# A change to a kernel

A Trainium2 kernel in raw Bass. Each change is traced through the code before it is run; then its result is given, and at the end why.

## The inputs

From the reference program:

~~~python
kernel_name = 'mk_decoder_postln_d1_seqx_r2_952c42'
~~~

The reference program's inputs, by name, type and shape:

~~~text
x: float32 [16, 512, 512]
ctx_1024: float32 [16, 512, 512]
L0_attn_Wqkv: float32 [1536, 512]
L0_attn_Wout: float32 [512, 512]
L0_attn_Wgate: float32 [512, 512]
L0_attn_bgate: float32 [512]
L0_attn_decay_param: float32 [16]
L0_ffn_w_gate: float32 [1536, 512]
L0_ffn_w_up: float32 [1536, 512]
L0_ffn_w_down: float32 [512, 1536]
~~~

## The kernel

This version passes the check below. Parts that the changes do not touch are left out, as marked.

~~~python
import math
import numpy as np
import concourse.bass as bass
from concourse import mybir
from contextlib import ExitStack
F32 = mybir.dt.float32
F32R = mybir.dt.float32r
I16 = mybir.dt.int16
U16 = mybir.dt.uint16
ALU = mybir.AluOpType
ACT = mybir.ActivationFunctionType
AX = mybir.AxisListType
P = 128
NB, T, HID = 16, 512, 512
NH = 16
INNER = 1536
KC = HID // P
TT = T // P
MT = INNER // P
# ... lines 20 to 25 left out
QMAX16 = 32767.0
# ... lines 27 to 35 left out
def wait(eng, sem, value):
    if isinstance(value, int) and value <= 0:
        return
    eng.wait_ge(sem, value)
# ... lines 40 to 51 left out
def prepare_weights(nc, w_attn, w_ffn, w_ffn_t, wah, wal):
    NA = 5
    AR = 3
    with ExitStack() as ctx:
        used = []
        ctx.callback(lambda: (nc.clear_and_free_semaphores(used), nc.all_engine_barrier()))
        def sb(name, shape, dt=F32):
            return ctx.enter_context(nc.sbuf_tensor(name, shape, dt))
        def sem(name):
            return phase_semaphore(nc, used, name)
# ... lines 62 to 70 left out
        turned = [ctx.enter_context(nc.psum_tensor(f"w_turned{i}", [P, WG, T], F32)) for i in range(2)]
        wa_in = [sem(f"wa_in{i}") for i in range(AR)]
        raw_in = [sem(f"w_raw_in{i}") for i in range(2)]
        stored = [sem(f"w_stored{i}") for i in range(2)]
# ... lines 75 to 143 left out
                def quantize(g, u):
                    dve.wait_ge(ratio_ready, g + 1)
                    dve.tensor_scalar(w_int[:, u], w_int[:, u], MAGIC, -MAGIC, ALU.add, ALU.add).then_inc(int_ready, 1)
                    dve.wait_ge(int_ready, g + 1)
                    wait(dve, turned_ready, g - 1)
                    dve.tensor_tensor(blocks(w_deq[:, u]), blocks(w_int[:, u]), per_block(blk_scale[:, u]),
                                      ALU.mult).then_inc(deq_ready, 1)
# ... lines 151 to 169 left out
                def turn(g, u):
                    pe.wait_ge(deq_ready, g + 1)
                    wait(pe, copied, g - 1)
                    for m in range(WG):
                        for k in range(KC):
                            mm = pe.transpose(turned[u][:, m, k * P:(k + 1) * P], w_deq[:, u, m, k * P:(k + 1) * P], ident[:])
                    mm.then_inc(turned_ready, 1)
# ... lines 177 to 207 left out
        def sb(name, shape, dt=F32):
            return ctx.enter_context(nc.sbuf_tensor(name, shape, dt))
        def sem(name):
            return phase_semaphore(nc, used, name)
# ... lines 212 to 269 left out
        oh_ready, ol_ready, diff_ready = sem("oh_ready"), sem("ol_ready"), sem("diff_ready")
        gate_ready, tanh_ready, gated, mixed = sem("gate_ready"), sem("tanh_ready"), sem("gated"), sem("mixed")
# ... lines 272 to 612 left out
                def product(out, stat, mov, between=None):
                    n = len(stat)
                    for k in range(n):
                        (sh, sl_), (mh, ml) = stat[k], mov[k]
                        pe.matmul(out, sh, mh, start=(k == 0), stop=False)
                        pe.matmul(out, sh, ml, start=False, stop=False)
                        if between:
                            between(k)
                        mm = pe.matmul(out, sl_, mh, start=False, stop=(k == n - 1))
                    return mm
# ... lines 623 to 717 left out
NCH = NB * 3
CH = 4 * T
QUICK = 2
GM = 4
NG = MT // GM
NS = 2 * NB
# ... lines 724 to 729 left out
def ffn_phase(nc, x2_dram, w_ffn_t, q_dram, up_dram, gate_dram, gs_dram, amax_x2, out):
    SILU_SURE = 0.28
    with ExitStack() as ctx:
        used = []
        ctx.callback(lambda: (nc.clear_and_free_semaphores(used), nc.all_engine_barrier()))
        def sb(name, shape, dt=F32):
            return ctx.enter_context(nc.sbuf_tensor(name, shape, dt))
        def sem(name):
            return phase_semaphore(nc, used, name)
# ... lines 739 to 741 left out
        raw = sb("ff_raw", [P, 3, CH])
        group = sb("ff_group", [P, 3, CH])
        q16 = sb("ff_q16", [P, 2, KC, T], I16)
        hi = sb("ff_hi", [P, 2, KC, T], F32R)
        lo = sb("ff_lo", [P, 2, KC, T], F32R)
# ... lines 747 to 759 stand in the diff
        packed_all = sb("ff_packed_all", [P, 1 + NCH * GM])
        scales = sb("ff_scales", [P, 12])
        gmag = sb("ff_gmag", [P, 1])
        top16 = sb("ff_top16", [P, 2], I16)
# ... lines 764 to 766 left out
        amax_o = sb("ff_amax_o", [P, 1])
        part_max = sb("ff_part_max", [P, 1])
        tmp = sb("ff_tmp", [P, 8])
        best = sb("ff_best", [P, 8])
        best_at = sb("ff_best_at", [P, 8], mybir.dt.uint32)
        go_through = sb("ff_go_through", [P, 1], mybir.dt.int32)
# ... lines 773 to 776 left out
        var_eps = sb("ff_var_eps", [P, TT])
# ... lines 778 to 783 stand in the diff
        s_x, inv_x, s_u, inv_u, s_g, inv_g, s_gs, inv_gs, gs_factor, s_o, inv_o, o_factor = (
# ... lines 785 to 791 left out
        stored = [sem(f"ff_stored{i}") for i in range(3)]
        gs_stored = [sem(f"ff_gs_stored{i}") for i in range(3)]
        consts, amax_all, scale_ready, tick_done = sem("ff_consts"), sem("ff_amax_all"), sem("ff_scale_ready"), sem("ff_tick_done")
        turned, q_ready, hi_ready, lo_ready = sem("ff_turned"), sem("ff_q_ready"), sem("ff_hi_ready"), sem("ff_lo_ready")
        out_ready, evacuated = sem("ff_out_ready"), sem("ff_evacuated")
# ... lines 797 to 804 stand in the diff
            sem("ff_a_in"), sem("ff_a_g16"), sem("ff_a_sig"), sem("ff_a_sr"), sem("ff_a_gs"), sem("ff_a_max"),
            sem("ff_a_taken"), sem("ff_gs_max_part"), sem("ff_gs_reduced"), sem("ff_gs_again"))
        b_in, b_g16, b_u16, b_sig, b_sr, b_gs, b_prod, b_max, b_taken, b_stored = (
            sem("ff_b_in"), sem("ff_b_g16"), sem("ff_b_u16"), sem("ff_b_sig"), sem("ff_b_sr"), sem("ff_b_gs"),
            sem("ff_b_prod"), sem("ff_b_max"), sem("ff_b_taken"), sem("ff_b_stored"))
        d_up_in = [sem(f"ff_d_up_in{i}") for i in range(3)]
        d_gs_in = [sem(f"ff_d_gs_in{i}") for i in range(3)]
        d_x2_in = [sem(f"ff_d_x2_in{i}") for i in range(2)]
        d_stored = [sem(f"ff_d_stored{i}") for i in range(2)]
        up16_ready, o_known, o16_ready, oh_ready, ol_ready = (
            sem("ff_up16_ready"), sem("ff_o_known"), sem("ff_o16_ready"), sem("ff_oh_ready"), sem("ff_ol_ready"))
# ... lines 816 to 825 left out
        with nc.Block() as block:
            @block.sync
            def _(sp):
# ... lines 829 to 831 left out
                def load_weights(i):
                    wait(sp, wl_ready, i - 1)
                    at = (NG + i, i - NG, i)[i // NG]
                    sp.dma_start(w_stage[:, i % 2], w_ffn_t[at]).then_inc(w_in[i % 2], 16)
                def store_q(b, par):
                    sp.wait_ge(q_ready, KC * (b + 1))
                    sp.dma_start(q_dram[:, b], q16[:, par]).then_inc(q_stored[par], 16)
# ... lines 839 to 842 left out
                def gate_step(b, par, ahead, loads=True):
                    for g in range(NG):
                        sp.wait_ge(evacuated, GM * (NG * b + g + 1))
                        sp.dma_start(gate_dram[NG * b + g], group[:, g]).then_inc(stored[g], 16)
                        if g == 1 and ahead:
                            store_q(b + 1, 1 - par)
                            if loads:
                                load_x2(b + 2, par)
                def load_gate(b, g):
                    sp.dma_start(raw[:, g], gate_dram[NG * b + g]).then_inc(raw_in[g], 16)
                def up_step(b, par, ahead):
                    if ahead:
                        load_q(b + 1, 1 - par, 16 * (NB // 2))
                    for g in range(NG):
                        t = NG * b + g
                        if ahead:
                            sp.wait_ge(sr_ready, t + 1)
                            load_gate(b + 1, g)
                        sp.wait_ge(gs_ready, t + 1)
# ... lines 862 to 874 stand in the diff
                    for u in range(2):
                        gate_step(2 * i + 1 + u, (1 + u) % 2, True)
                gate_step(NB - 3, 1, True)
                gate_step(NB - 2, 0, True, False)
# ... lines 879 to 888 left out
                load_weights(7)
# ... lines 890 to 892 left out
                up_step(NB - 1, 1, False)
# ... lines 894 to 906 stand in the diff
                    with sp.Fori(0, NCH - 1) as t:
                        sp.wait_ge(a_gs, t + 1)
                        sp.dma_start(group[:, 0], gate_dram[t + 1]).then_inc(a_in, 16)
                    sp.wait_ge(gs_again, 1)
                    sp.dma_start(group[:, 0], gate_dram[0]).then_inc(b_in, 16)
                    sp.dma_start(group[:, 1], up_dram[0]).then_inc(b_in, 16)
                    with sp.Fori(0, NCH - 1) as t:
                        sp.wait_ge(b_gs, t + 1)
                        sp.dma_start(gs_chunks[t], gs16[:, 0]).then_inc(b_stored, 16)
                        sp.wait_ge(b_taken, t + 2)
                        sp.dma_start(group[:, 0], gate_dram[t + 1]).then_inc(b_in, 16)
                        sp.dma_start(group[:, 1], up_dram[t + 1]).then_inc(b_in, 16)
                    sp.wait_ge(b_gs, NCH)
# ... lines 920 to 935 stand in the diff
                sp.wait_ge(o_reduced, 1)
                def down_loads(b, par, k, ahead):
                    if k is not None:
                        sp.wait_ge(d_stored[par], 16 * k)
                    sp.dma_start(x2_res[:, par], x2_dram[b]).then_inc(d_x2_in[par], 16)
                    if ahead:
                        for g in range(NG):
# ... lines 943 to 949 stand in the diff
                with sp.Fori(1, NB // 2 - 1) as i:
# ... lines 951 to 957 left out
            def _(pool):
# ... lines 959 to 982 left out
                with pool.Fori(0, (NB - 2) // 2) as i:
# ... lines 984 to 990 stand in the diff
                    pool.wait_ge(gs_max_part, 1)
# ... lines 992 to 1003 stand in the diff
                    pool.wait_ge(ve_ready, b + 1)
# ... lines 1005 to 1013 stand in the diff
                    for u in range(2):
                        for g in range(NG):
                            round_up(2 * i + u, u, g)
# ... lines 1017 to 1021 left out
            def _(act):
                def weights_high(i):
                    act.wait_ge(w_in[i % 2], 16 * (i // 2 + 1))
# ... lines 1025 to 1036 stand in the diff
                    act.wait_ge(q_in[par], 16 * (b // 2 + 1) if isinstance(b, int) else 16 * ((b - par) >> 1) + 16)
                    for c in range(KC):
                        act.activation(hi[:, par, c], q16[:, par, c], ACT.Copy).then_inc(hi_ready, 1)
                def evacuate(s, par, g, tiles):
                    for m in tiles:
                        n = MT * s + GM * g + m
                        act.wait_ge(out_ready, n + 1)
                        act.activation(group[:, g, m * T:(m + 1) * T], out_ps[(GM * g + m) % 6][:], ACT.Copy,
                                       scale=s_x).then_inc(evacuated, 1)
                def gate_step(b, par, ahead, first=False):
                    for g in range(NG):
# ... lines 1048 to 1058 stand in the diff
                    if not (first and g < 2):
                        act.wait_ge(gs_ready, t - 1)
                    act.activation(g16[:, (NG * par + g) % 2], raw[:, g], ACT.Copy, scale=inv_g).then_inc(g16_ready, 1)
                def gate_chunk_sigmoid(b, par, g):
# ... lines 1063 to 1111 stand in the diff
                gate_chunk_sigmoid(0, 0, 0)
# ... lines 1113 to 1118 left out
                with act.If(every > 0):
# ... lines 1120 to 1127 left out
                    with act.Fori(0, NCH) as t:
                        act.wait_ge(b_in, 32 * t + 32)
                        act.activation(g16[:, 1], group[:, 1], ACT.Copy, scale=inv_u).then_inc(b_u16, 1)
# ... lines 1131 to 1137 stand in the diff
                    for j in range(TT):
                        cols = slice(j * HID, (j + 1) * HID)
                        act.activation(x2_res[:, par, cols], x2_res[:, par, cols], ACT.Identity, scale=rstd[:, j:j + 1],
# ... lines 1141 to 1149 stand in the diff
                    act.activation(flat(hi[:, sl]), o16[:, sl].bitcast(I16), ACT.Copy).then_inc(oh_ready, 1)
# ... lines 1151 to 1164 left out
            def _(dve):
                def weights_low(i):
                    dve.wait_ge(wh_ready, i + 1)
                    dve.tensor_tensor(group_of(wl, i), w_stage[:, i % 2], group_of(wh, i).bitcast(F32),
                                      ALU.subtract).then_inc(wl_ready, 1)
                def low(s, par):
                    for c in range(KC):
                        dve.wait_ge(hi_ready, KC * s + c + 1)
                        dve.tensor_tensor(lo[:, par, c], q16[:, par, c], hi[:, par, c].bitcast(F32),
                                          ALU.subtract).then_inc(lo_ready, 1)
# ... lines 1175 to 1220 stand in the diff
                    for u in range(2):
                        gate_step(2 * i + 1 + u, (1 + u) % 2, True)
                gate_step(NB - 1, 1, False)
# ... lines 1224 to 1230 stand in the diff
                dve.wait_ge(sc, 1)
                n = quantizer(dve, s_g, inv_g, gmag[:], sc, 1)
                dve.tensor_scalar(top16[:, 0:1], gate_top_all[:, 0:1], inv_g, 0.0, ALU.mult, ALU.add).then_inc(top_ready, 1)
                dve.tensor_scalar(tmp[:, 3:4], s_g, SIG_STEP, None, ALU.mult).then_inc(sc, 1)
# ... lines 1235 to 1239 left out
                dve.wait_ge(sc, 4)
                dve.tensor_tensor(tmp[:, 4:5], amax_gs[:], tmp[:, 3:4], ALU.mult).then_inc(sc, 1)
                dve.wait_ge(sc, 5)
# ... lines 1243 to 1271 stand in the diff
                    with dve.Fori(0, NCH) as t:
# ... lines 1273 to 1282 stand in the diff
                    dve.tensor_copy(part_max[:], amax_gs[:]).then_inc(gs_max_part, 1)
                    dve.wait_ge(gs_reduced, 1)
                    dve.tensor_tensor(tmp[:, 4:5], tmp[:, 3:4], amax_gs[:], ALU.mult).then_inc(sc, 1)
                    dve.wait_ge(sc, 16)
# ... lines 1287 to 1291 left out
                    def product_again(t):
                        dve.wait_ge(b_sig, t + 1)
                        dve.tensor_scalar(sr16[:, 0], group[:, 0], 65536.0, 0.0, ALU.mult, ALU.add).then_inc(b_sr, 1)
                        dve.wait_ge(b_sr, t + 1)
                        wait(dve, b_stored, 16 * t)
# ... lines 1297 to 1305 stand in the diff
                    product_again(0)
# ... lines 1307 to 1319 stand in the diff
                dve.tensor_tensor(tmp[:, 1:2], tmp[:, 0:1], amax_o[:], ALU.mult).then_inc(o_known, 1)
                dve.wait_ge(o_known, 2)
                quantizer(dve, s_o, inv_o, tmp[:, 1:2], o_known, 2)
                dve.tensor_tensor(o_factor, tmp[:, 0:1], inv_o, ALU.mult).then_inc(o_known, 1)
                dve.wait_ge(o_known, 5)
                def product(b, par, g):
                    t = NG * b + g
# ... lines 1327 to 1338 stand in the diff
                    dve.wait_ge(d_x2_in[par], 16 * (k + 1))
                    for j in range(TT):
                        n = TT * b + j + 1
                        cols = slice(j * HID, (j + 1) * HID)
# ... lines 1343 to 1350 left out
                def norm_bias(b):
                    dve.wait_ge(rstd_ready, b + 1)
# ... lines 1353 to 1359 stand in the diff
                    ol_chunk(b, par, 1)
                    if k is not None:
                        sums(b - 1, 1 - par, k)
# ... lines 1363 to 1369 stand in the diff
                down_step(3, 1, 1)
# ... lines 1371 to 1374 left out
                down_step(NB - 1, 1, NB // 2 - 1, ahead=False)
                norm_bias(NB - 2)
                sums(NB - 1, 1, NB // 2 - 1)
                norm_bias(NB - 1)
# ... lines 1379 to 1390 stand in the diff
                    if not (first and m < 6):
                        pe.wait_ge(evacuated, MT * s + m - 5)
                    for k in range(KC):
# ... lines 1394 to 1396 left out
                        mm = pe.matmul(o, wl[:, m, k], hi[:, par, k], start=False, stop=(k == KC - 1))
                    mm.then_inc(out_ready, 1)
                def step(s, par, turn_next=False, weights=None, first=False):
                    pe.wait_ge(lo_ready, KC * (s + 1))
                    for m in range(MT):
# ... lines 1402 to 1412 stand in the diff
                    for u in range(2):
# ... lines 1414 to 1420 left out
                        step(2 * i + u, u)
# ... lines 1422 to 1431 stand in the diff
                                mh, ml = (w[:, g * KC:(g + 1) * KC, k] for w in (wh, wl))
                                pe.matmul(o, hi[:, sl, k, rows], mh, start=(g == 0 and k == 0), stop=False)
                                pe.matmul(o, hi[:, sl, k, rows], ml, start=False, stop=False)
                                mm = pe.matmul(o, lo[:, sl, k, rows], mh, start=False, stop=(g == NG - 1 and k == KC - 1))
# ... lines 1436 to 1449 left out
    up_dram = scratch("up_products", (NCH, P, CH))
# ... lines 1451 to 1483 left out
    rows = r.results[0]["out_rows"]
    return np.ascontiguousarray(rows.transpose(0, 2, 1, 3)).reshape(NB, T, HID)
~~~

## The check

Each version is built for the chip and then run in the instruction-level simulator with its race detector on. The run must end, and the outputs must be finite and agree with the reference within bounds. A version can fail by a data race, a semaphore race, a deadlock, NaN or inf, wrong values, a read of memory that it has not written, or a refusal by the build. The simulator fills memory that was never written with NaN and refuses most reads of bytes that still belong to an earlier tile. The race detector takes semaphore waits and drains, with what follows from them, as order. Queue order serves between TensorE's matmuls and transposes, except in the row-tile case below; on another engine it does not order a compute instruction's write after an earlier compute instruction's read, whatever the distance. It also counts as data races, when nothing orders them, two engines on one PSUM bank and 32-partition quadrant, reads included; two matmuls from different row tiles of one tiling mode into one bank and quadrant; and two Pool instructions in which different Q7 cores both read or both write the same 16 partitions, the cores being counted from each operand's start partition. A wait on an engine's compute instruction covers its earlier compute instructions. Most reads of SBUF or PSUM bytes last written under another tensor's name are refused, padding included.

## Change 1, to the kernel above

~~~diff
--- before.py
+++ after.py
@@ -747,13 +747,14 @@
         g16 = sb("ff_g16", [P, 2, CH], I16)
         sr16 = sb("ff_sr16", [P, 2, CH], U16)
         gs16 = sb("ff_gs16", [P, 3, CH], I16)
-        prod = sb("ff_prod", [P, 2, CH])
+        up_abs = sb("ff_up_abs", [P, 2, CH])
         cand_g = sb("ff_cand_g", [P, QUICK, T], I16)
         cand_u = sb("ff_cand_u", [P, QUICK, T], I16)
+        cand_up = sb("ff_cand_up", [P, QUICK, T])
+        cells = sb("ff_cells", [P, 2, GM])
         ident = sb("ff_ident", [P, P])
         gate_max = sb("ff_gate_max", [P, 2, NCH])
-        up_max = sb("ff_up_max", [P, NCH])
-        cell_max = sb("ff_cell_max", [P, NCH * GM])
+        up_max = sb("ff_up_max", [P, NCH + GM - 1])
         gate_top = sb("ff_gate_top", [P, 2])
         gate_top_all = sb("ff_gate_top_all", [P, 2])
         packed = sb("ff_packed", [P, 1 + NCH * GM])
@@ -778,6 +779,7 @@
         rstd = sb("ff_rstd", [P, TT])
         nmr = sb("ff_nmr", [P, TT])
         x2 = raw
+        cell_max = packed[:, 1:]
         up16, o16, x2_res = g16, sr16, group
         banks = [ctx.enter_context(nc.psum_tensor(f"ff_ps{i}", [P, T], F32)) for i in range(8)]
         turn_ps, out_ps = banks[0:2], banks[2:8]
@@ -797,8 +799,10 @@
         gate_max_ready, gate_top_ready, gate_top_known = sem("ff_gate_max_ready"), sem("ff_gate_top_ready"), sem("ff_gate_top_known")
         top_ready, top_sig_ready, gs_known = sem("ff_top_ready"), sem("ff_top_sig_ready"), sem("ff_gs_known")
         g16_ready, sig_ready, sr_ready, gs_ready = sem("ff_g16_ready"), sem("ff_sig_ready"), sem("ff_sr_ready"), sem("ff_gs_ready")
-        up_max_ready, prod_ready, cell_ready = sem("ff_up_max_ready"), sem("ff_prod_ready"), sem("ff_cell_ready")
+        up_max_ready, abs_ready, search_ready, cell_ready = (
+            sem("ff_up_max_ready"), sem("ff_abs_ready"), sem("ff_search_ready"), sem("ff_cell_ready"))
         sc, packed_ready, all_ready, decided = sem("ff_sc"), sem("ff_packed_ready"), sem("ff_all_ready"), sem("ff_decided")
+        cells_known, amax_o_clear = sem("ff_cells_known"), sem("ff_amax_o_clear")
         cand_in, cand_ready, cand_prod, o_max_part, o_reduced = (
             sem("ff_cand_in"), sem("ff_cand_ready"), sem("ff_cand_prod"), sem("ff_o_max_part"), sem("ff_o_reduced"))
         a_in, a_g16, a_sig, a_sr, a_gs, a_max, a_taken, gs_max_part, gs_reduced, gs_again = (
@@ -862,13 +866,15 @@
                         sp.dma_start(gs_dram[b, g], gs16[:, g]).then_inc(gs_stored[g], 16)
                         sp.wait_ge(evacuated, GM * (NG * (NB + b) + g + 1))
                         sp.dma_start(up_dram[t], group[:, g]).then_inc(stored[g], 16)
+                        if not ahead and g == 1:
+                            load_weights(2 * NG + 2)
                 load_x2(0, 0)
                 load_weights(0)
                 load_weights(1)
                 load_x2(1, 1)
-                store_q(0, 0)
                 load_weights(2)
                 load_weights(3)
+                store_q(0, 0)
                 load_weights(4)
                 gate_step(0, 0, True)
                 with sp.Fori(0, (NB - 2) // 2 - 1) as i:
@@ -894,13 +900,20 @@
                 for g in range(NG):
                     sp.wait_ge(sr_ready, NCH - NG + g + 1)
                     sp.dma_start(raw[:, g], up_dram[g]).then_inc(d_up_in[g], 16)
-                load_weights(8)
                 for g in range(NG):
                     sp.wait_ge(gs_stored[g], 16 * NB)
                     sp.wait_ge(stored[g], 16 * NS)
                 gs_chunks = gs_dram.rearrange("b g p c -> (b g) p c")
                 def load_gs(b, g):
                     sp.dma_start(gs16[:, g], gs_dram[b, g]).then_inc(d_gs_in[g], 16)
+                sp.wait_ge(cells_known, 1)
+                places = [sp.value_load(best_at[0:1, n:n + 1], min_val=0, max_val=NCH * GM - 1) for n in range(QUICK)]
+                for n in range(QUICK):
+                    chunk = nc.s_assert_within(places[n] >> 2, 0, NCH - 1, skip_runtime_bounds_check_because=(
+                        "a cell below NCH * GM shifted by two is below NCH"))
+                    cols = bass.ds((places[n] & 3) * T, T)
+                    sp.dma_start(cand_up[:, n], up_dram[chunk, :, cols]).then_inc(cand_in, 16)
+                    sp.dma_start(cand_g[:, n], gs_chunks[chunk, :, cols]).then_inc(cand_in, 16)
                 every = all_needed(sp)
                 with sp.If(every > 0):
                     sp.dma_start(group[:, 0], gate_dram[0]).then_inc(a_in, 16)
@@ -920,16 +933,10 @@
                     sp.dma_start(gs_chunks[NCH - 1], gs16[:, 0]).then_inc(b_stored, 16)
                     sp.wait_ge(b_stored, 16 * NCH)
                     sp.wait_ge(b_taken, NCH + 1)
+                    sp.wait_ge(cand_in, 32 * QUICK)
                     for g in range(NG):
                         load_gs(0, g)
                 with sp.Else():
-                    cells = [sp.value_load(best_at[0:1, n:n + 1], min_val=0, max_val=NCH * GM - 1) for n in range(QUICK)]
-                    for n in range(QUICK):
-                        chunk = nc.s_assert_within(cells[n] >> 2, 0, NCH - 1, skip_runtime_bounds_check_because=(
-                            "a cell below NCH * GM shifted by two is below NCH"))
-                        cols = bass.ds((cells[n] & 3) * T, T)
-                        sp.dma_start(cand_g[:, n], gs_chunks[chunk, :, cols]).then_inc(cand_in, 16)
-                        sp.dma_start(prod[:, 0, n * T:(n + 1) * T], up_dram[chunk, :, cols]).then_inc(cand_in, 16)
                     sp.wait_ge(cell_ready, NCH)
                     for g in range(NG):
                         load_gs(0, g)
@@ -943,7 +950,7 @@
                             t = NG * b + g
                             sp.wait_ge(up16_ready, t + 1)
                             sp.dma_start(raw[:, g], up_dram[t + NG]).then_inc(d_up_in[g], 16)
-                            sp.wait_ge(o16_ready, t + 1)
+                            sp.wait_ge(o16_ready, t + TT)
                             load_gs(b + 1, g)
                 down_loads(0, 0, None, True)
                 down_loads(1, 1, None, True)
@@ -984,7 +991,8 @@
                     for u in range(2):
                         up_step(2 * i + 1 + u, (1 + u) % 2, True)
                 up_step(NB - 1, 1, False)
-                pool.wait_ge(packed_ready, 2)
+                pool.wait_ge(packed_ready, 1)
+                pool.wait_ge(cell_ready, NCH)
                 pool.partition_all_reduce(packed_all[:], packed[:], P, bass.bass_isa.ReduceOp.max).then_inc(all_ready, 1)
                 every = all_needed(pool)
                 with pool.If(every > 0):
@@ -992,12 +1000,11 @@
                     pool.partition_all_reduce(amax_gs[:], amax_gs[:], P, bass.bass_isa.ReduceOp.max).then_inc(gs_reduced, 1)
                 with pool.Else():
                     pool.memset(part_max[:], 0.0).then_inc(gs_reduced, 1)
-                def round_up(b, par, g, first=False):
+                def round_up(b, par, g):
                     t = NG * b + g
                     pool.wait_ge(d_up_in[g], 16 * (b + 1))
-                    if not (first and g < 2):
-                        pool.wait_ge(o16_ready, t - 1)
-                    pool.wait_ge(tick_done, NCH + t)
+                    pool.wait_ge(o16_ready, t + TT - 2)
+                    pool.wait_ge(tick_done, NCH + t - 2)
                     pool.tensor_tensor(tick[:], mhalf[:, 0:1], mhalf[:, 0:1], ALU.mult).then_inc(tick_done, 1)
                     pool.tensor_scalar(up16[:, (NG * par + g) % 2], raw[:, g], inv_u, 0.0, ALU.mult, ALU.add).then_inc(up16_ready, 1)
                 def root(b):
@@ -1005,9 +1012,8 @@
                     pool.tensor_tensor(rstd[:], var_eps[:], mhalf[:], ALU.pow).then_inc(rstd_ready, 1)
                 pool.wait_ge(o_max_part, 1)
                 pool.partition_all_reduce(amax_o[:], amax_o[:], P, bass.bass_isa.ReduceOp.max).then_inc(o_reduced, 1)
-                round_up(0, 0, 0, True)
-                round_up(0, 0, 1, True)
-                round_up(0, 0, 2, True)
+                pool.wait_ge(up16_ready, 2)
+                round_up(0, 0, 2)
                 for g in range(NG):
                     round_up(1, 1, g)
                 with pool.Fori(1, NB // 2) as i:
@@ -1025,12 +1031,12 @@
                     if i >= NG:
                         act.wait_ge(out_ready, MT * (NB * (i // NG) - 1) + GM * (i % NG + 1))
                     act.activation(group_of(wh, i), w_stage[:, i % 2], ACT.Copy).then_inc(wh_ready, 1)
-                def quantize(b, par):
-                    for c in range(KC):
+                def quantize(b, par, tiles, turn_to=turn_ps):
+                    for c in tiles:
                         act.wait_ge(turned, KC * b + c + 1)
                         if c == 0 and not (isinstance(b, int) and b < 2):
                             act.wait_ge(q_stored[par], 16 * (b // 2) if isinstance(b, int) else 16 * ((b - par) >> 1))
-                        act.activation(q16[:, par, c], turn_ps[c % 2][:], ACT.Copy, scale=inv_x).then_inc(q_ready, 1)
+                        act.activation(q16[:, par, c], turn_to[c % len(turn_to)][:], ACT.Copy, scale=inv_x).then_inc(q_ready, 1)
                         act.wait_ge(q_ready, KC * b + c + 1)
                         act.activation(hi[:, par, c], q16[:, par, c], ACT.Copy).then_inc(hi_ready, 1)
                 def high(b, par):
@@ -1048,11 +1054,14 @@
                         if not first:
                             act.wait_ge(stored[g], 16 * b)
                             act.wait_ge(gate_max_ready, 2 * (NG * (b - 1) + g) + 2)
-                        evacuate(b, par, g, range(GM))
-                        if first and g < NG - 1:
-                            weights_high(g + 1)
+                        evacuate(b, par, g, (0, 1))
                         if g == 1 and ahead:
-                            quantize(b + 1, 1 - par)
+                            quantize(b + 1, 1 - par, (2, 3))
+                        evacuate(b, par, g, (2, 3))
+                        if g == 0 and ahead:
+                            quantize(b + 1, 1 - par, (0, 1))
+                        if not ahead:
+                            weights_high(NG + g)
                 def gate_chunk_16(b, par, g, first=False):
                     t = NG * b + g
                     act.wait_ge(raw_in[g], 16 * (b + 1))
@@ -1063,49 +1072,49 @@
                     t = NG * b + g
                     act.wait_ge(g16_ready, t + 1)
                     act.activation(raw[:, g], g16[:, (NG * par + g) % 2], ACT.Sigmoid, scale=s_g).then_inc(sig_ready, 1)
+                def magnitude(t, par, g, cols=slice(0, CH)):
+                    act.activation(up_abs[:, (NG * par + g) % 2, cols], group[:, g, cols], ACT.Abs).then_inc(abs_ready, 1)
                 def up_step(b, par, ahead, first=False):
                     for g in range(NG):
+                        t = NG * b + g
                         nb, npar, ng = (b, par, g + 1) if g < NG - 1 else (b + 1, 1 - par, 0)
-                        more = g < NG - 1 or ahead
                         act.wait_ge(stored[g], 16 * (NB + b))
                         if first:
                             act.wait_ge(gate_max_ready, 2 * (NG * (NB - 1) + g) + 2)
                         else:
-                            act.wait_ge(up_max_ready, NG * (b - 1) + g + 1)
-                            act.wait_ge(prod_ready, NG * (b - 1) + g + 1)
-                        evacuate(NB + b, par, g, (0, 1))
-                        if more:
+                            act.wait_ge(up_max_ready, t - 2)
+                        if g == NG - 1 and not ahead:
+                            act.wait_ge(search_ready, GM * (t - 1))
+                            for m in range(GM):
+                                evacuate(NB + b, par, g, (m,))
+                                act.wait_ge(evacuated, GM * (NG * (NB + b) + g) + m + 1)
+                                magnitude(t, par, g, slice(m * T, (m + 1) * T))
+                        else:
+                            evacuate(NB + b, par, g, (0, 1))
                             gate_chunk_16(nb, npar, ng, first and ng > 0)
-                        evacuate(NB + b, par, g, (2,))
-                        if more:
+                            evacuate(NB + b, par, g, (2,))
                             gate_chunk_sigmoid(nb, npar, ng)
-                        evacuate(NB + b, par, g, (3,))
-                        if first and g < NG - 1:
-                            weights_high(NG + g + 1)
+                            evacuate(NB + b, par, g, (3,))
+                            act.wait_ge(evacuated, GM * (NG * (NB + b) + g + 1))
+                            wait(act, search_ready, GM * (t - 1))
+                            magnitude(t, par, g)
+                        if g == 0 and ahead:
+                            high(b + 1, 1 - par)
                         if not ahead:
                             weights_high(2 * NG + g)
-                        if g == 1 and ahead:
-                            high(b + 1, 1 - par)
                 weights_high(0)
+                weights_high(1)
                 act.wait_ge(scale_ready, 2)
-                quantize(0, 0)
+                quantize(0, 0, range(KC), banks[0:KC])
+                weights_high(2)
                 gate_step(0, 0, True, True)
                 gate_step(1, 1, True)
                 with act.Fori(1, (NB - 2) // 2) as i:
                     for u in range(2):
                         gate_step(2 * i + u, u, True)
                 gate_step(NB - 2, 0, True)
-                act.wait_ge(stored[0], 16 * (NB - 1))
-                act.wait_ge(gate_max_ready, 2 * (NG * (NB - 2)) + 2)
-                evacuate(NB - 1, 1, 0, range(GM))
-                weights_high(NG)
-                act.wait_ge(stored[1], 16 * (NB - 1))
-                act.wait_ge(gate_max_ready, 2 * (NG * (NB - 2) + 1) + 2)
-                evacuate(NB - 1, 1, 1, range(GM))
+                gate_step(NB - 1, 1, False)
                 high(0, 0)
-                act.wait_ge(stored[2], 16 * (NB - 1))
-                act.wait_ge(gate_max_ready, 2 * (NG * (NB - 2) + 2) + 2)
-                evacuate(NB - 1, 1, 2, range(GM))
                 act.wait_ge(top_ready, 1)
                 act.activation(top_sig[:], top16[:, 0:1], ACT.Sigmoid, scale=s_g).then_inc(top_sig_ready, 1)
                 gate_chunk_16(0, 0, 0, True)
@@ -1131,7 +1140,7 @@
                         gate_again(b_g16, b_sig, b_g16, t + 1, group[:, 0])
                 with act.Else():
                     act.wait_ge(cand_in, 32 * QUICK)
-                    act.activation(cand_u[:].rearrange("p n t -> p (n t)"), prod[:, 0, 0:QUICK * T], ACT.Copy,
+                    act.activation(cand_u[:].rearrange("p n t -> p (n t)"), cand_up[:].rearrange("p n t -> p (n t)"), ACT.Copy,
                                    scale=inv_u).then_inc(cand_ready, 1)
                 def normalise(b, par):
                     act.wait_ge(nmr_ready, b + 1)
@@ -1141,9 +1150,18 @@
                                        bias=nmr[:, j:j + 1]).then_inc(norm_ready, 1)
                     act.wait_ge(norm_ready, TT * (b + 1))
                     act.dma_start(out[b], x2_res[:, par]).then_inc(d_stored[par], 16)
+                def oh_first():
+                    for j in range(TT):
+                        rows = slice(j * P, (j + 1) * P)
+                        act.wait_ge(o16_ready, j + 1)
+                        act.activation(hi[:, 0, :, rows], o16[:, 0].bitcast(I16).rearrange("p (k t) -> p k t", t=T)[:, :, rows],
+                                       ACT.Copy).then_inc(oh_ready, 1)
                 def oh_chunk(b, par, g):
                     t = NG * b + g
-                    act.wait_ge(o16_ready, t + 1)
+                    if isinstance(b, int) and t == 0:
+                        oh_first()
+                        return
+                    act.wait_ge(o16_ready, t + TT)
                     if not (isinstance(b, int) and b == 0 and g < 2):
                         act.wait_ge(part_used, TT * (t - 1))
                     sl = (NG * par + g) % 2
@@ -1175,46 +1193,59 @@
                 def gate_step(b, par, ahead, first=False):
                     for g in range(NG):
                         t = NG * b + g
-                        if g == 2 and ahead:
+                        if g == 1 and ahead:
                             low(b + 1, 1 - par)
-                        if first and g > 0:
-                            weights_low(g)
+                        if first and g == 0:
+                            weights_low(2)
                         dve.wait_ge(evacuated, GM * (t + 1))
                         dve.tensor_reduce(gate_max[:, 0, bass.ds(t, 1)], group[:, g], AX.X, ALU.max).then_inc(gate_max_ready, 1)
                         dve.tensor_reduce(gate_max[:, 1, bass.ds(t, 1)], group[:, g], AX.X, ALU.min, negate=True).then_inc(gate_max_ready, 1)
-                def gated(b, par, g):
+                        if not ahead:
+                            weights_low(NG + g)
+                def gated(b, par, g, after=None):
                     t = NG * b + g
                     sl = (NG * par + g) % 2
                     dve.wait_ge(sr_ready, t + 1)
                     if not (isinstance(b, int) and b == 0):
                         dve.wait_ge(gs_stored[g], 16 * b)
+                    if after is not None:
+                        dve.wait_ge(abs_ready, after + 1)
+                        dve.wait_ge(gs_ready, after + 1)
+                        wait(dve, cell_ready, after - 1)
                     dve.scalar_tensor_tensor(gs16[:, g], sr16[:, sl], gs_factor, g16[:, sl], ALU.mult, ALU.mult).then_inc(gs_ready, 1)
+                def search(par, g, m):
+                    sl = (NG * par + g) % 2
+                    cols = slice(m * T, (m + 1) * T)
+                    dve.tensor_tensor_reduce(up_abs[:, sl, cols], gs16[:, g, cols], up_abs[:, sl, cols], 1.0, -3e38, ALU.mult, ALU.max,
+                                             cells[:, sl, m:m + 1]).then_inc(search_ready, 1)
+                def keep_cells(t, par, g):
+                    dve.wait_ge(search_ready, GM * (t + 1))
+                    dve.tensor_copy(cell_max[:, bass.ds(GM * t, GM)], cells[:, (NG * par + g) % 2]).then_inc(cell_ready, 1)
                 def up_step(b, par, ahead, first=False):
                     for g in range(NG):
                         t = NG * b + g
-                        nb, npar, ng = (b, par, g + 1) if g < NG - 1 else (b + 1, 1 - par, 0)
-                        if g == 2 and ahead:
+                        if g == 1 and ahead:
                             low(NB + b + 1, 1 - par)
-                        if first and g > 0:
-                            weights_low(NG + g)
-                        dve.wait_ge(evacuated, GM * (NG * (NB + b) + g + 1))
-                        dve.tensor_reduce(up_max[:, bass.ds(t, 1)], group[:, g], AX.X, ALU.max,
+                        pb, ppar, pg = (b, par, g - 1) if g > 0 else (b - 1, 1 - par, NG - 1)
+                        if first and g == 0:
+                            gated(b, par, g)
+                            continue
+                        dve.wait_ge(evacuated, GM * (NG * (NB + pb) + pg + 1))
+                        dve.tensor_reduce(up_max[:, bass.ds(t - 1, 1)], group[:, pg], AX.X, ALU.max,
                                           apply_absolute_value=True).then_inc(up_max_ready, 1)
-                        dve.wait_ge(gs_ready, t + 1)
-                        dve.tensor_tensor(prod[:, 0], gs16[:, g], group[:, g], ALU.mult).then_inc(prod_ready, 1)
-                        dve.wait_ge(prod_ready, t + 1)
-                        dve.tensor_reduce(cell_max[:, bass.ds(GM * t, GM)], prod[:, 0].rearrange("p (m t) -> p m t", t=T), AX.X,
-                                          ALU.max, apply_absolute_value=True).then_inc(cell_ready, 1)
-                        if g < NG - 1 or ahead:
-                            gated(nb, npar, ng)
-                        if not ahead and g < NG - 1:
-                            weights_low(2 * NG + g)
+                        gated(b, par, g, t - 1)
+                        for m in range(GM):
+                            search(ppar, pg, m)
+                        keep_cells(t - 1, ppar, pg)
+                        if not ahead and g > 0:
+                            weights_low(2 * NG + g - 1)
+                weights_low(0)
+                weights_low(1)
                 dve.wait_ge(amax_all, 1)
                 dve.tensor_scalar(s_x, amax_x2[:], 1.0 / QMAX16, TINY, ALU.mult, ALU.max).then_inc(scale_ready, 1)
                 dve.wait_ge(scale_ready, 1)
                 dve.reciprocal(inv_x, s_x).then_inc(scale_ready, 1)
                 dve.wait_ge(scale_ready, 2)
-                weights_low(0)
                 low(0, 0)
                 gate_step(0, 0, True, True)
                 with dve.Fori(0, (NB - 2) // 2) as i:
@@ -1224,7 +1255,6 @@
                 dve.wait_ge(gate_max_ready, 2 * NCH)
                 for n in range(2):
                     dve.tensor_reduce(gate_top[:, n:n + 1], gate_max[:, n], AX.X, ALU.max).then_inc(gate_top_ready, 1)
-                weights_low(NG)
                 low(NB, 0)
                 dve.wait_ge(gate_top_known, 1)
                 dve.tensor_tensor(gmag[:], gate_top_all[:, 0:1], gate_top_all[:, 1:2], ALU.max).then_inc(sc, 1)
@@ -1243,29 +1273,45 @@
                 n = quantizer(dve, s_gs, inv_gs, tmp[:, 4:5], sc, 5)
                 dve.tensor_tensor(gs_factor, tmp[:, 3:4], inv_gs, ALU.mult).then_inc(gs_known, 1)
                 dve.wait_ge(gs_known, 1)
-                gated(0, 0, 0)
+                dve.tensor_scalar(tmp[:, 5:6], inv_gs, SILU_SURE, 1.0, ALU.mult, ALU.add).then_inc(sc, 1)
+                dve.memset(amax_o[:], 0.0).then_inc(amax_o_clear, 1)
                 up_step(0, 0, True, True)
                 with dve.Fori(0, (NB - 2) // 2) as i:
                     for u in range(2):
                         up_step(2 * i + 1 + u, (1 + u) % 2, True)
                 up_step(NB - 1, 1, False)
-                dve.wait_ge(up_max_ready, NCH)
+                dve.wait_ge(cell_ready, NCH - 2)
+                dve.wait_ge(gs_ready, NCH)
+                for m in range(GM):
+                    cols = slice(m * T, (m + 1) * T)
+                    dve.wait_ge(evacuated, MT * NS - GM + m + 1)
+                    dve.tensor_reduce(up_max[:, NCH - 1 + m:NCH + m], group[:, NG - 1, cols], AX.X, ALU.max,
+                                      apply_absolute_value=True).then_inc(up_max_ready, 1)
+                    dve.wait_ge(abs_ready, NCH + m)
+                    search(1, NG - 1, m)
+                dve.wait_ge(up_max_ready, NCH + GM - 1)
                 dve.tensor_reduce(packed[:, 0:1], up_max[:], AX.X, ALU.max).then_inc(packed_ready, 1)
-                dve.wait_ge(cell_ready, NCH)
-                dve.tensor_copy(packed[:, 1:], cell_max[:]).then_inc(packed_ready, 1)
-                dve.memset(amax_o[:], 0.0).then_inc(sc, 1)
+                dve.wait_ge(search_ready, GM * NCH)
+                dve.tensor_copy(cell_max[:, GM * (NCH - 1):], cells[:, (NG + NG - 1) % 2]).then_inc(cell_ready, 1)
                 dve.wait_ge(all_ready, 1)
                 dve.max(best[:], packed_all[:, 1:]).then_inc(sc, 1)
                 dve.wait_ge(sc, 9)
+                dve.max_index(best_at[:], best[:], packed_all[:, 1:]).then_inc(cells_known, 1)
                 n = quantizer(dve, s_u, inv_u, packed_all[:, 0:1], sc, 9)
-                dve.max_index(best_at[:], best[:], packed_all[:, 1:]).then_inc(sc, 1)
-                dve.scalar_tensor_tensor(tmp[:, 1:2], s_u, 2.0 * QMAX16, best[:, QUICK:QUICK + 1], ALU.mult, ALU.add).then_inc(sc, 1)
+                dve.scalar_tensor_tensor(tmp[:, 6:7], tmp[:, 5:6], packed_all[:, 0:1], best[:, QUICK:QUICK + 1],
+                                         ALU.mult, ALU.max).then_inc(sc, 1)
+                dve.wait_ge(sc, 12)
+                dve.scalar_tensor_tensor(tmp[:, 1:2], s_u, 2.0 * QMAX16, tmp[:, 6:7], ALU.mult, ALU.add).then_inc(sc, 1)
                 dve.wait_ge(sc, 13)
                 dve.tensor_tensor(tmp[:, 2:3], tmp[:, 1:2], best[:, 0:1], ALU.is_ge).then_inc(sc, 1)
                 dve.wait_ge(sc, 14)
-                dve.scalar_tensor_tensor(tmp[:, 5:6], tmp[:, 4:5], SILU_SURE, tmp[:, 2:3], ALU.is_lt, ALU.max).then_inc(sc, 1)
+                dve.scalar_tensor_tensor(tmp[:, 7:8], tmp[:, 4:5], SILU_SURE, tmp[:, 2:3], ALU.is_lt, ALU.max).then_inc(sc, 1)
                 dve.wait_ge(sc, 15)
-                dve.tensor_copy(go_through[:], tmp[:, 5:6]).then_inc(decided, 1)
+                dve.tensor_copy(go_through[:], tmp[:, 7:8]).then_inc(decided, 1)
+                weights_low(2 * NG + NG - 1)
+                def round_up(g):
+                    dve.wait_ge(d_up_in[g], 16)
+                    dve.tensor_scalar(up16[:, g], raw[:, g], inv_u, 0.0, ALU.mult, ALU.add).then_inc(up16_ready, 1)
                 every = all_needed(dve)
                 with dve.If(every > 0):
                     dve.memset(amax_gs[:], 0.0).then_inc(a_taken, 1)
@@ -1273,10 +1319,10 @@
                         dve.wait_ge(a_sig, t + 1)
                         dve.tensor_scalar(sr16[:, 0], group[:, 0], 65536.0, 0.0, ALU.mult, ALU.add).then_inc(a_sr, 1)
                         dve.wait_ge(a_sr, t + 1)
-                        dve.tensor_tensor(prod[:, 0], g16[:, 0], sr16[:, 0], ALU.mult).then_inc(a_gs, 1)
+                        dve.tensor_tensor(up_abs[:, 0], g16[:, 0], sr16[:, 0], ALU.mult).then_inc(a_gs, 1)
                         dve.wait_ge(a_gs, t + 1)
                         dve.wait_ge(a_taken, t + 1)
-                        dve.tensor_reduce(part_max[:], prod[:, 0], AX.X, ALU.max, apply_absolute_value=True).then_inc(a_max, 1)
+                        dve.tensor_reduce(part_max[:], up_abs[:, 0], AX.X, ALU.max, apply_absolute_value=True).then_inc(a_max, 1)
                         dve.wait_ge(a_max, t + 1)
                         dve.tensor_tensor(amax_gs[:], amax_gs[:], part_max[:], ALU.max).then_inc(a_taken, 1)
                     dve.wait_ge(a_taken, NCH + 1)
@@ -1297,9 +1343,9 @@
                         dve.scalar_tensor_tensor(gs16[:, 0], sr16[:, 0], gs_factor, g16[:, 0], ALU.mult, ALU.mult).then_inc(b_gs, 1)
                         dve.wait_ge(b_gs, t + 1)
                         dve.wait_ge(b_u16, t + 1)
-                        dve.tensor_tensor(prod[:, 0], gs16[:, 0], g16[:, 1], ALU.mult).then_inc(b_prod, 1)
+                        dve.tensor_tensor(up_abs[:, 0], gs16[:, 0], g16[:, 1], ALU.mult).then_inc(b_prod, 1)
                         dve.wait_ge(b_prod, t + 1)
-                        dve.tensor_reduce(part_max[:], prod[:, 0], AX.X, ALU.max, apply_absolute_value=True).then_inc(b_max, 1)
+                        dve.tensor_reduce(part_max[:], up_abs[:, 0], AX.X, ALU.max, apply_absolute_value=True).then_inc(b_max, 1)
                         dve.wait_ge(b_max, t + 1)
                         dve.tensor_tensor(amax_o[:], amax_o[:], part_max[:], ALU.max).then_inc(b_taken, 1)
                         dve.wait_ge(b_taken, t + 2)
@@ -1307,13 +1353,16 @@
                     with dve.Fori(1, NCH) as t:
                         product_again(t)
                     dve.memset(part_max[:], 0.0).then_inc(o_max_part, 1)
+                    round_up(0)
+                    round_up(1)
                 with dve.Else():
+                    round_up(0)
                     dve.wait_ge(cand_ready, 1)
-                    dve.tensor_tensor(prod[:, 1, 0:QUICK * T], cand_g[:].rearrange("p n t -> p (n t)"),
+                    dve.tensor_tensor(up_abs[:, 1, 0:QUICK * T], cand_g[:].rearrange("p n t -> p (n t)"),
                                       cand_u[:].rearrange("p n t -> p (n t)"), ALU.mult).then_inc(cand_prod, 1)
                     dve.wait_ge(cand_prod, 1)
-                    dve.tensor_reduce(amax_o[:], prod[:, 1, 0:QUICK * T], AX.X, ALU.max, apply_absolute_value=True).then_inc(o_max_part, 1)
-                weights_low(2 * NG + NG - 1)
+                    dve.tensor_reduce(amax_o[:], up_abs[:, 1, 0:QUICK * T], AX.X, ALU.max, apply_absolute_value=True).then_inc(o_max_part, 1)
+                    round_up(1)
                 dve.wait_ge(o_reduced, 1)
                 dve.tensor_tensor(tmp[:, 0:1], s_gs, s_u, ALU.mult).then_inc(o_known, 1)
                 dve.wait_ge(o_known, 1)
@@ -1327,12 +1376,27 @@
                     sl = (NG * par + g) % 2
                     dve.wait_ge(d_gs_in[g], 16 * (b + 1))
                     dve.wait_ge(up16_ready, t + 1)
-                    wait(dve, ol_ready, t - 1)
+                    if not (isinstance(b, int) and t < 2):
+                        dve.wait_ge(ol_ready, t + TT - 2)
                     dve.scalar_tensor_tensor(o16[:, sl].bitcast(I16), gs16[:, g], o_factor, up16[:, sl],
                                              ALU.mult, ALU.mult).then_inc(o16_ready, 1)
+                def first_chunk():
+                    gs0, o0, up0 = (a.rearrange("p (k t) -> p k t", t=T) for a in (gs16[:, 0], o16[:, 0].bitcast(I16), up16[:, 0]))
+                    dve.wait_ge(d_gs_in[0], 16)
+                    dve.wait_ge(up16_ready, 1)
+                    for j in range(TT + 1):
+                        if j < TT:
+                            rows = slice(j * P, (j + 1) * P)
+                            dve.scalar_tensor_tensor(o0[:, :, rows], gs0[:, :, rows], o_factor, up0[:, :, rows],
+                                                     ALU.mult, ALU.mult).then_inc(o16_ready, 1)
+                        if j > 0:
+                            rows = slice((j - 1) * P, j * P)
+                            dve.wait_ge(oh_ready, j)
+                            dve.tensor_tensor(lo[:, 0, :, rows], o0[:, :, rows], hi[:, 0, :, rows].bitcast(F32),
+                                              ALU.subtract).then_inc(ol_ready, 1)
                 def ol_chunk(b, par, g):
                     sl = (NG * par + g) % 2
-                    dve.wait_ge(oh_ready, NG * b + g + 1)
+                    dve.wait_ge(oh_ready, NG * b + g + TT)
                     dve.tensor_tensor(flat(lo[:, sl]), o16[:, sl].bitcast(I16), flat(hi[:, sl]).bitcast(F32),
                                       ALU.subtract).then_inc(ol_ready, 1)
                 def sums(b, par, k):
@@ -1353,7 +1417,8 @@
                     dve.scalar_tensor_tensor(nmr[:], msum[:], -0.5, rstd[:], ALU.mult, ALU.mult).then_inc(nmr_ready, 1)
                 def down_step(b, par, k=None, bias=True, ahead=True):
                     product(b, par, 1)
-                    ol_chunk(b, par, 0)
+                    if not isinstance(b, int) or b > 0:
+                        ol_chunk(b, par, 0)
                     if k is not None and bias:
                         norm_bias(b - 2)
                     product(b, par, 2)
@@ -1363,7 +1428,7 @@
                     if ahead:
                         product(b + 1, 1 - par, 0)
                     ol_chunk(b, par, 2)
-                product(0, 0, 0)
+                first_chunk()
                 down_step(0, 0)
                 down_step(1, 1, 0, False)
                 down_step(2, 0, 0)
@@ -1379,12 +1444,12 @@
             @block.tensor
             def _(pe):
                 pe.wait_ge(consts, 3)
-                def turn(b, par, tiles):
+                def turn(b, par, tiles, turn_to=turn_ps):
                     pe.wait_ge(x2_in[par], 16 * (b // 2 + 1) if isinstance(b, int) else 16 * ((b - par) >> 1) + 16)
                     for c in tiles:
-                        wait(pe, q_ready, KC * b + c - 1)
+                        wait(pe, q_ready, KC * b + c - 1 if turn_to is turn_ps else 0)
                         for j in range(TT):
-                            mm = pe.transpose(turn_ps[c % 2][:, j * P:(j + 1) * P],
+                            mm = pe.transpose(turn_to[c % len(turn_to)][:, j * P:(j + 1) * P],
                                               x2[:, par, j * HID + c * P:j * HID + (c + 1) * P], ident[:])
                         mm.then_inc(turned, 1)
                 def tile(s, par, m, first):
@@ -1402,11 +1467,11 @@
                         if weights is not None and m % GM == 0:
                             pe.wait_ge(wl_ready, weights + m // GM + 1)
                         tile(s, par, m, first)
+                        if m == 3 and turn_next:
+                            turn(s + 1, 1 - par, (0, 1))
                         if m == 5 and turn_next:
-                            turn(s + 1, 1 - par, (0, 1))
-                        if m == 7 and turn_next:
                             turn(s + 1, 1 - par, (2, 3))
-                turn(0, 0, range(KC))
+                turn(0, 0, range(KC), banks[0:KC])
                 step(0, 0, True, 0, True)
                 step(1, 1, True)
                 with pe.Fori(1, (NB - 2) // 2) as i:
@@ -1422,10 +1487,14 @@
                 def down_step(b, par):
                     for g in range(NG):
                         sl = (NG * par + g) % 2
-                        pe.wait_ge(ol_ready, NG * b + g + 1)
+                        t = NG * b + g
+                        if not isinstance(b, int) or t > 0:
+                            pe.wait_ge(ol_ready, t + TT)
                         if g == 0 and (not isinstance(b, int) or b > 1):
                             pe.wait_ge(sum_ready, TT * (b - 1))
                         for j in range(TT):
+                            if isinstance(b, int) and t == 0:
+                                pe.wait_ge(ol_ready, j + 1)
                             rows = slice(j * P, (j + 1) * P)
                             o = banks[TT * par + j][:].rearrange("p (m n) -> p m n", n=P)
                             for k in range(KC):
~~~

### Trace

1. The diff, in order.
- Tensors: `prod` becomes `up_abs`; `cand_up` and `cells` are new; `up_max` is [P, 51]; `cell_max` is now `packed[:, 1:]`.
- Semaphores: `abs_ready`, `search_ready`, `cells_known`, `amax_o_clear` arrive and `prod_ready` goes.
- SP: `load_weights(8)` moves into the last `up_step`, `store_q(0, 0)` moves later, and the candidate loads move ahead of the branch.
- Pool: new waits on `packed_ready`/`cell_ready`; `round_up` starts at t=2.
- ACT: `quantize` is split (0,1)/(2,3), `magnitude` is added, weights are staged earlier, `oh_first` is added.
- DVE: `up_step` lags one chunk, `search`/`keep_cells` are added, the decision has a new bound, `round_up(0)`/`round_up(1)` and `first_chunk` are added.
- PE: first turn on `banks[0:KC]`, turns at m=3 and m=5, `ol_ready` offset by TT.

2. Weight pipeline. SP's `load_weights(2)`, `(3)`, `(4)` need `wl_ready` 1, 2, 3. DVE runs `weights_low(0)` and `(1)` before `amax_all`, so 1 and 2 arrive without `q_ready`. `store_q(0, 0)` needs `q_ready` 4 from ACT, which needs x2 and the scale. `weights_low(2)` runs in gate step 0 after `weights_high(2)`. Group 3 waits `out_ready` 12·15+4 = 184, which ACT has passed after evacuating g=0 of step 15. Group 8: SP needs `wl_ready` 7, given by `weights_low(6)` at DVE's g=1 of the last up step, before ACT needs `w_in[0]` = 80 at g=2. The positions of loads 5 and 6 are in left-out lines; no printed line makes a cycle with them.

3. First turn. Chunks 0..3 go to banks 0..3, while tiles 0 and 1 write `out_ps[0:2]`, banks 2 and 3, with no `evacuated` wait. Can PE overwrite them while ACT reads? `step` waits `lo_ready` 4, which follows `hi_ready` 4 and hence `q_ready` 4: ordered. For b=1, chunk 0 waits `q_ready` 3 and chunk 1 waits 4, so banks 0 and 1 are read out.

4. Later turns. After tile 3 PE turns (0,1); ACT quantizes them after g=0. After tile 5 PE turns (2,3), needing `q_ready` 4b'+1 and +2 from those two; ACT quantizes (2,3) after tiles 4 and 5. No cycle. `hi[1-par]` is free, because evacuating step b's tiles implies that step b-1's matmuls finished: the Trainium skill's TensorE page states that MATMULs complete in program order.

5. Up steps, at t=0, 1, 3, 47. At t=0 DVE only runs `gated`. At t=1 it reduces chunk 0, `gated` waits `abs_ready` 1 and `gs_ready` 1, then `search` runs on chunk 0. At t=3 ACT evacuates into `group[:, 0]`; its own earlier `magnitude(0)` read it. Is that write ordered? At t=2 ACT waited `search_ready` 4, which follows `abs_ready` 1. DVE's read is covered by `up_max_ready` 1. `up_abs` slot t%2 is rewritten after `search_ready` 4(t-1), so chunk t-2 is done. `cells` is reused after `cell_ready` t-2. `gs16[:, g]` is rewritten at t+3, after `keep_cells` waited for that chunk's searches.

6. Can this lag deadlock? ACT at t needs `gs_ready` t, `search_ready` 4(t-1) and `up_max_ready` t-2, all from DVE iterations up to t-1. DVE at t needs ACT's `magnitude(t-1)` and `sr_ready` t+1, both from ACT's previous iteration plus Pool. At g=1 DVE's `low` needs `high`, issued by ACT at the end of g=0. Progress holds.

7. The tail. ACT's last chunk evacuates singly: values 381..384 match DVE's `MT * NS - GM + m + 1`. `abs_ready` reaches 48..51, matching `NCH + m`. `up_max_ready` is 47+4 = 51, `search_ready` 192, `cell_ready` 47+1 = 48. Every `packed` column is written before Pool's two waits pass.

8. `sc` numbering. The removed memset increment is replaced by `tmp[:, 5:6]`, giving 8; `best` gives 9. The quantizer adds two (as `o_known` goes 2 to 4 before `o_factor` makes 5), so 11; `tmp[:, 6:7]` makes 12, `tmp[:, 1:2]` 13. `max_index` now counts on `cells_known`. All waits agree. The signed search loses negative products; the bound `0.28 * inv_gs + 1` times the up maximum covers them, since silu stays above -0.28. Values stay right.

9. Candidate loads. SP has waited `gs_stored` and `stored` in full, then `cells_known`; four DMAs give 64 = `32 * QUICK`. ACT reads `cand_up` after 64. In the If branch `gs_chunks[t]` is rewritten, yet SP waits `cand_in` only at that branch's end. Does that race? Likely not: SP issues the `cand_g` read and the `gs_chunks` store on one queue, with its wait for `gs_again` between them, and it matters only if the branch runs. It runs only when `amax_gs` < 0.28 or when the third cell, or the negative bound, plus twice the up maximum reaches the best product. For ordinary drawn data those margins are small against products near 32767 times the up values, so the Else path is the expected one.

10. Down phase. `o16_ready`, `oh_ready` and `ol_ready` each get four increments for chunk 0, so chunk t ends at t+4. The `product` wait t+2 covers chunk t-2; `ol_chunk`, `oh_chunk`, PE and `load_gs` wait t+4; Pool waits t+2 for its `up16` slot. PE's first trip waits `ol_ready` j+1, and `lo`/`hi` columns `rows` are written by then. DVE skips `ol_chunk` for chunk 0, already done in `first_chunk`.

11. `up16_ready` has two incrementing engines. DVE makes 1 and 2; Pool waits for 2 before its first increment. Unambiguous. `tick_done` at t=2 waits 48, then rises by one. DVE's write of `g16` follows its own `gs_ready` 48 wait.

12. Space. Printed large tensors: raw and group 48 KiB, q16 8, hi/lo 32, g16/sr16/gs16 28, up_abs 16, candidates 8: 140 KiB = 143,360 bytes. With `wh`/`wl` inferred at 24,576 bytes each and `w_stage` at 16,384 the sum is 208,896. The limit of about 208 KiB leaves about 3,900. The small ones, `ident` 512, `gate_max` 384, `up_max` 204, two packed at 772, `cells` 32 and scalars, come to about 3 KiB, somewhat more if padded. It seems to fit, narrowly; some sizes are in left-out lines.

13. Weighing. The DRAM pair of step 9 needs the rare branch, and space is tight but appears to hold. The riskiest new access on the normal path is ACT's rewrite of `group` after its own `magnitude`, closed by `wait(act, search_ready, GM * (t - 1))`. The forecast is a pass.

Verdict before the run: it passes the check (chance of passing: 77 in 100).

### Result

The version passed the check. It also gave the right result on a Trainium2 chip.

## Why change 1 passed

A near version deadlocked:

~~~text
DeadlockException: Deadlock detected!
simulate(): machine quiescent with 16 timeline(s) still parked — deadlock:
  The program has branches, so an instruction said to be still to come may never run.
  Core 0: PL is stuck at I-4521 (PartitionAllRedu
~~~

From that version to this one:

~~~diff
--- before.py
+++ after.py
@@ -992,5 +992,6 @@
                         up_step(2 * i + 1 + u, (1 + u) % 2, True)
                 up_step(NB - 1, 1, False)
-                pool.wait_ge(packed_ready, 2)
+                pool.wait_ge(packed_ready, 1)
+                pool.wait_ge(cell_ready, NCH)
                 pool.partition_all_reduce(packed_all[:], packed[:], P, bass.bass_isa.ReduceOp.max).then_inc(all_ready, 1)
                 every = all_needed(pool)
~~~

The most fragile place is the handshake before Pool's `partition_all_reduce(packed_all[:], packed[:], ...)`. The old DVE code raised `packed_ready` twice: once by the reduce into `packed[:, 0:1]`, once by the copy of `cell_max` into `packed[:, 1:]`. Both let `pool.wait_ge(packed_ready, 2)` pass in the earlier kernel. Change 1 makes `cell_max = packed[:, 1:]` and deletes that copy, so `packed_ready` ends at 1.

The cells are now counted by `cell_ready`: `keep_cells` runs for chunks 0 to 46, giving 47, and the last `tensor_copy` into `cell_max[:, GM * (NCH - 1):]` makes 48 = NCH. The new pair, `pool.wait_ge(packed_ready, 1)` and `pool.wait_ge(cell_ready, NCH)`, therefore passes and covers every column of `packed`.

The near version differs only in keeping the wait for 2 in place of the new pair. Its run ended with Pool stuck at I-4521, a PartitionAllReduce. The message is cut before the semaphore, but the waits ahead of this reduce are the only ones that differ and the version with them changed passed, so this is the reduce behind the wait on `packed_ready`. DVE then waits on `all_ready`, and others behind it. The deciding rule, from the code's counts, is that a wait above the total of a semaphore's increments never passes.

The trace in hindsight. Step 7 decided it: it counts `cell_ready` at 48 and has Pool's two waits cover `packed`, but it never counts `packed_ready`'s single increment, the point on which the near version hung. Step 9 is false in "amax_gs < 0.28": the code compares `tmp[:, 4:5]`, which is `amax_gs` times `tmp[:, 3:4]`, with `SILU_SURE`. The `cand_g` read and `gs_chunks` store that step 9 weighed in the If branch stand in this version; nothing printed shows that branch running, so the pass says nothing of them. The accepted build settles step 12's space, which rested on inferred sizes for `wh`, `wl` and `w_stage`. Step 2 left the positions of loads 5 and 6 open; the pass shows no deadlock there.

To carry over. When a change deletes an instruction that carried an increment, recount that semaphore's total against every wait on it, and check that the data the deleted instruction covered has another wait.
